# A change to a kernel

A Trainium2 kernel in raw Bass. Each change is traced through the code before it is run; then its result is given, and at the end why.

## The inputs

From the reference program:

~~~python
kernel_name = 'mk_prb_d1_jaxref_r4_10e0ce'
~~~

The reference program's inputs, by name, type and shape:

~~~text
L0_attn_x: float32 [2, 2048, 256]
L0_attn_W_in: float32 [256, 1024]
L0_attn_conv_w: float32 [512, 4]
L0_attn_conv_b: float32 [512]
L0_attn_W_x: float32 [512, 96]
L0_attn_W_dt: float32 [64, 512]
L0_attn_b_dt: float32 [512]
L0_attn_A_log: float32 [512, 16]
L0_attn_D: float32 [512]
L0_attn_W_out: float32 [512, 256]
L0_ffn_ln1_g: float32 [256]
L0_ffn_ln1_b: float32 [256]
L0_ffn_ln2_g: float32 [256]
L0_ffn_ln2_b: float32 [256]
L0_ffn_wq: float32 [256, 256]
L0_ffn_bq: float32 [256]
L0_ffn_wk: float32 [256, 256]
L0_ffn_bk: float32 [256]
L0_ffn_wv: float32 [256, 256]
L0_ffn_bv: float32 [256]
L0_ffn_wo: float32 [256, 256]
L0_ffn_bo: float32 [256]
L0_ffn_gate_w: float32 [256, 8]
L0_ffn_gate_b: float32 [8]
L0_ffn_w1: float32 [8, 256, 1024]
L0_ffn_b1: float32 [8, 1024]
L0_ffn_w2: float32 [8, 1024, 256]
L0_ffn_b2: float32 [8, 256]
~~~

## The kernel

This version passes the check below. Parts that the changes do not touch are left out, as marked.

~~~python
from contextlib import ExitStack
import concourse.bass as bass
from concourse import mybir
ALU = mybir.AluOpType
ACT = mybir.ActivationFunctionType
AX = mybir.AxisListType
F32 = mybir.dt.float32
BF16 = mybir.dt.bfloat16
I32 = mybir.dt.int32
F32R = mybir.dt.float32r
ds = bass.ds
P = 128
BANK = 512
EPS = 1e-5
HEADS = 16
HD = 16
GH = 4
VW = HD + 1
STACK = 3 * HD
HALF = P // 2
Q_PARTS = [0, 0, 1]
K_PARTS = [0, 1, 0]
MT = 256
SUMS_KEPT = 28
class Place:
    def __init__(self, nc, ctx, phase):
        self.nc, self.ctx, self.phase = nc, ctx, phase
    def sb(self, name, shape, dt=F32):
        return self.ctx.enter_context(self.nc.sbuf_tensor(f"{self.phase}_{name}", shape, dt))
    def ps(self, name, shape, dt=F32):
        return self.ctx.enter_context(self.nc.psum_tensor(f"{self.phase}_{name}", shape, dt))
    def sem(self, name):
        return self.ctx.enter_context(self.nc.semaphore(f"{self.phase}_{name}"))
class Chain:
    def __init__(self, eng, sem):
        self.eng, self.sem, self.base, self.n = eng, sem, 0, 0
# ... lines 37 to 62 left out
def phase_project(nc, x, g1, b1, wq, bq, wk, bk, wv, bv, xnT_d, parts_d, v_d, mv1, rstd1, mamba_in, mamba_w, conv_w, bc_d, first, batches):
    T, C = x.shape
    KC = C // P
    TG = BANK // P
    NCH = T // BANK
    NB = NCH // batches
    PAD = xnT_d.shape[2] - BANK
    RX = 3
    with ExitStack() as ctx:
# ... lines 72 to 77 left out
        WC, WZ, WX, CBI = mamba_w[0], mamba_w[1], mamba_w[2], mamba_w[5]
        XT, XS, E, DR, GT = first
        TAPS, DI = conv_w.shape
        JT, R, N2 = DI // P, DR.shape[0] - bc_d.shape[1], bc_d.shape[1]
# ... lines 82 to 95 left out
        VS = [m.sb(f"vs{s}", [P, TG, HEADS, VW]) for s in range(2)]
# ... lines 97 to 100 left out
        id_ready = m.sem("id_ready")
        ones_ready = m.sem("ones_ready")
# ... lines 103 to 132 left out
        with nc.Block() as block:
            @block.gpsimd
            def _(pool):
# ... lines 136 to 148 left out
                def value_bias(c):
                    pool.wait_ge(v_sb, TG * (c + 1))
                    v = VS[c % 2][:, :, :, 0:HD]
                    pool.tensor_tensor(v, v, BV[:, :].rearrange("p (h d) -> p h d", d=HD).unsqueeze(1)
                                       .to_broadcast([P, TG, HEADS, HD]), ALU.add).then_inc(v_done, 1)
# ... lines 154 to 159 left out
                def tap(n):
                    k, a = divmod(n, TAPS)
                    a = TAPS - 1 - a
                    pool.tensor_tensor(WC[:, k, a, :], WC[:, k, 0, :], CW[:, a, :], ALU.mult).then_inc(wc_done, 1)
# ... lines 164 to 175 left out
            def _(sp):
# ... lines 177 to 182 left out
                for dst, src in ((G, g1), (B, b1)):
                    sp.dma_start(dst[:, :], src).then_inc(w_in, 16)
                sp.dma_start(WC[:, :, 0, :], mamba_in[0]).then_inc(mamba_ld, 16)
                for dst, src in zip(mamba_w[1:], mamba_in[1:]):
                    sp.dma_start(dst, src).then_inc(mamba_ld, 16)
                sp.dma_start(CW[:, :, :], conv_w.rearrange("(o k) d -> o k d", o=1).to_broadcast([P, TAPS, DI])
                             ).then_inc(mamba_ld, 16)
                sp.wait_ge(ones_ready, 1)
# ... lines 191 to 206 left out
                def store_values(c):
                    sp.wait_ge(v_done, c + 1)
                    b, cb = divmod(c, NB)
                    sp.dma_start(v_d[b, cb * BANK:(cb + 1) * BANK, :].rearrange("(t p) x -> p t x", p=P),
                                 VS[c % 2][:, :, :, :].rearrange("p t h x -> p t (h x)")).then_inc(v_out[c % 2], 16)
                def load_first(s):
                    sp.dma_start(XT[s][:, :, :], xnT_d[s, :, :].rearrange("(k p) t -> p k t", p=P)).then_inc(xt_ld, 16)
                for c in range(NCH):
                    if c == 3:
                        sp.wait_ge(none_out, 16 * batches)
# ... lines 217 to 227 left out
                sp.dma_start(bc_d[0, :, :], DR[R:R + N2, :]).then_inc(xt_ld, 16)
# ... lines 229 to 234 left out
                sp.wait_ge(none_out, 16 * batches)
            @block.tensor
            def _(pe):
# ... lines 238 to 283 left out
                pe.wait_ge(id_ready, 2)
# ... lines 285 to 303 left out
                def gate_first(n, j):
                    into(n, [(WZ[:, k, j * P:(j + 1) * P], XT[0][:, k, PAD:PAD + BANK]) for k in range(KC)])
# ... lines 306 to 312 left out
                into(2, [(WX[:, j, :], XS[:, j, :]) for j in range(JT)], R + N2)
# ... lines 314 to 316 left out
            def _(act):
# ... lines 318 to 337 left out
                def copy_values(c):
                    if c >= 2:
                        act.wait_ge(v_out[c % 2], 16 * (c // 2))
                    for t in range(TG):
                        act.wait_ge(v_ps, TG * c + t + 1)
                        act.copy(VS[c % 2][:, t, :, 0:HD], pV[t % 2][:, 0:C].rearrange("p (h d) -> p h d", d=HD)
# ... lines 344 to 348 left out
                act.wait_ge(ones_ready, 3)
# ... lines 350 to 362 left out
                def conv_silu(half):
                    rows = slice(2 * half, 2 * half + 2)
# ... lines 365 to 369 left out
                for j in range(JT):
                    act.wait_ge(qk_ps, 4 * NCH + j + 1)
                    act.activation(E[:, j, :], pQ[j % 2][:, :], ACT.Identity, bias=CBI[:, j:j + 1]).then_inc(qk_hi, 1)
# ... lines 373 to 383 left out
            def _(dve):
                dve.memset(NONE[:, :, :], 0.0).then_inc(ones_ready, 1)
                for n in range(2):
                    dve.memset(VS[n][:, :, :, HD:VW], 1.0).then_inc(ones_ready, 1)
                chain = Chain(dve, norm_s)
                def first_norm(c):
                    mv = mv1[:, c * TG:(c + 1) * TG, :]
# ... lines 391 to 398 left out
                def second_norm(c):
                    mv, r = mv1[:, c * TG:(c + 1) * TG, :], rstd1[:, c * TG:(c + 1) * TG]
# ... lines 401 to 408 left out
                def scaled_rows(c):
# ... lines 410 to 412 left out
                    dve.sem_inc(r2_done, 1)
# ... lines 414 to 443 left out
                for c in range(NCH):
# ... lines 445 to 449 left out
                        second_norm(c + 2)
                    low(c, 2)
                    low(c, 3)
                    if c + 1 < NCH:
# ... lines 454 to 460 stand in the diff
    KT = L // P
    QT = BANK // P
    GC = GH * HD
    NG = batches * HEADS // GH
    NI = NG * QC
    RING = 4
    NX = 3
    NSM = GH * QT * QC
    SM_KT = NSM // KT
    NRED = NSM + KT
    PAIRS = GH // 2
    MROWS = 2
    STACK_M = STACK + MROWS
    LOADS = 13
    LEAD = 6 * SM_KT
    MROW_IN = 16 * MROWS * (P // 32)
    NIDS = ids_d.shape[0] // P
    WO, GW, GBI, G2, B2, XN, XB, INVA, OT0 = kept
    NCH, TG, C = len(XN), BANK // P, XN[0].shape[2]
# ... lines 480 to 488 stand in the diff
        MN = m.sb("mn", [P, GH * QT])
        MS = m.sb("ms", [P, MROWS, GH * QT], F32R)
        MT = [m.sb(f"mt{n}", [P, 32]) for n in range(2)]
        MOB = m.sb("mob", [P, TG, C])
        BO = m.sb("bo", [P, C])
        SS = m.sb("ss", [SUMS_KEPT * GH, BANK])
# ... lines 495 to 499 left out
        ops_in = [m.sem(f"ops_in{s}") for s in range(RING)]
        mrow_in = [m.sem(f"mrow_in{s}") for s in range(RING)]
        ones_ready = m.sem("ones_ready")
# ... lines 503 to 527 left out
        def blocks(n):
            first = n + (n + SM_KT // 2 - 1) // SM_KT
            count = 2 if n % SM_KT == SM_KT // 2 else 1
            return [(first + a, a, BANK // count) for a in range(count)]
        def order(n):
            pair, rest = divmod(n, 2 * QT * QC)
            qt, rest = divmod(rest, 2 * QC)
            part, h = divmod(rest, 2)
            return pair, qt, part, h
# ... lines 537 to 543 left out
        with nc.Block() as block:
            @block.sync
            def _(sp):
                def load(i, s):
                    g, qc, slot, _ = where(i, s)
                    for a in range(3):
                        if a == 2:
                            sp.wait_ge(ones_ready, 2 * slot + 2)
                        for h in range(2):
                            rows = slice(h * HALF + a * HD, h * HALF + (a + 1) * HD)
                            sp.dma_start(QS[slot][rows, :, :].bitcast(F32),
                                         parts_d[0, Q_PARTS[a]][ds(g * GC, GC), qc * BANK:(qc + 1) * BANK]
                                         .rearrange("(n h c) t -> h c n t", h=2, c=HD)[h]
                                         ).then_inc(ops_in[slot], 16)
                            sp.dma_start(KS[slot][rows, :, :].bitcast(F32),
                                         parts_d[1, K_PARTS[a]][ds(g * GC, GC), :]
                                         .rearrange("(n h c) t -> h c n t", h=2, c=HD)[h]
                                         ).then_inc(ops_in[slot], 16)
                    b, gb = divmod(g, HEADS // GH)
                    sp.dma_start(VS[slot][:, :, :, :].rearrange("p k h x -> p k (h x)"),
                                 v_d[b, :, gb * GH * VW:(gb + 1) * GH * VW].rearrange("(k p) x -> p k x", p=P)
                                 ).then_inc(ops_in[slot], 16)
                def max_rows(i, s):
                    _, _, slot, _ = where(i, s)
                    sp.wait_ge(m_turned, i * RING + (s + 1))
                    for a in range(MROWS):
                        rows = QS[slot][STACK + a:STACK + a + HALF + 1:HALF, :, :].bitcast(F32).rearrange(
                            "h p (t g i) -> h (p t) g i", g=P // 32, i=32)
                        j = a * 2 * PAIRS * QT
                        for g in range(P // 32):
                            sp.dma_start(rows[:, :, g, :], MT[s % 2][g * 32 + j:g * 32 + j + 2 * PAIRS * QT, :]
# ... lines 575 to 581 stand in the diff
                sp.dma_start(ids_d.rearrange("(p n) o -> p (n o)", p=P), FILLI[:, :]).then_inc(ids_out, 16)
                def body(i, s, left):
                    if left >= 3:
                        sp.wait_ge(pv_done, i * (RING * KT) + (s * KT + 2))
                        load(i, s + 3)
                    if left >= 1:
                        max_rows(i, s + 1)
                    if left == 3:
                        for n in range(2):
                            sp.wait_ge(o_out[n], 16 * (SUMS_KEPT // 2 + 2))
                        sp.dma_start(SS[:, :], oraw_d[0:SUMS_KEPT].rearrange("i (h r) q -> (i h) r q", r=P // GH)[:, HD, :]
                                     ).then_inc(sums_in, 16)
                    if left == 0:
                        sp.wait_ge(inverted, 1)
                        sp.dma_start(rs_d[0:SUMS_KEPT * GH, :], SS[:, :]).then_inc(inv_out, 16)
                        sp.wait_ge(inv_out, 16)
                        for g in range(HEADS // GH):
                            first = g * QC
                            sp.dma_start(INVA[g * GH:(g + 1) * GH, :, :],
                                         rs_d[first * GH:(first + QC) * GH, :].rearrange("(c h) q -> h c q", h=GH)
                                         ).then_inc(inv_out, 16)
                            raw = oraw_d[first].rearrange("(h r) q -> h r q", r=P // GH)
                            half = slice((g % 2) * GC, (g % 2 + 1) * GC)
                            sp.dma_start(OT0[half, g // 2, :], raw[:, 0:HD, :]).then_inc(inv_out, 16)
                    sp.wait_ge(o_sb, i * RING + (s + 3))
                    sp.dma_start(oraw_d[ds(i * RING + s, 1), :, :].rearrange("i p q -> p (i q)"),
                                 OE[s % 2][:, :]).then_inc(o_out[s % 2], 16)
                bodies(sp, body)
                sp.wait_ge(inv_out, 16 + 32 * (HEADS // GH))
                sp.wait_ge(ids_out, 16)
                for n in range(2):
# ... lines 613 to 619 stand in the diff
                for dst, src in ((WO[:, :, :], wo.rearrange("(k p) n -> p k n", p=P)), (BO[:, :], bcast_rows(bo, P)),
                                 (GW[:, :, :], gate_w.rearrange("(k p) n -> p k n", p=P)),
                                 (GBI[:, :], bcast_rows(gate_b, P)), (G2[:, :], g2), (B2[:, :], b2)):
                    pool.dma_start(dst, src).then_inc(w_in, 16)
                pool.wait_ge(w_in, 16 * 6)
# ... lines 625 to 632 left out
                def rows_in(c):
                    pool.wait_ge(pv_done, (3 * c + 2) * KT)
                    rows = slice(c * BANK, (c + 1) * BANK)
                    for dst, src in ((XB[c], x), (MOB, mo_d)):
                        pool.dma_start(dst[:, :, :], src[rows, :].rearrange("(t p) c -> p t c", p=P)).then_inc(x_in, 16)
                    pool.wait_ge(x_in, 32 * (c + 1))
                    mean = mv1[:, c * TG:(c + 1) * TG, 0].unsqueeze(2).to_broadcast([P, TG, C])
                    rstd = rstd1[:, c * TG:(c + 1) * TG].unsqueeze(2).to_broadcast([P, TG, C])
# ... lines 641 to 654 left out
            def _(pe):
                def scores_max(i, s, n0, n1):
                    _, _, slot, use = where(i, s)
                    for n in range(n0, n1):
                        pair, qt, part, h = order(n)
                        rows = slice(h * HALF, h * HALF + STACK)
                        if n == 0:
                            pe.wait_ge(ops_in[slot], use * (16 * LOADS) + 16 * LOADS)
                        for e, a, width in blocks(n):
                            if s > 0 or e >= NX:
                                pe.wait_ge(x_max, i * (RING * NRED) + (s * NRED + freed(s, e)))
                            keys = part * BANK + a * width
                            pe.matmul(pX[bank(s, e)][:, 0:width], QS[slot][rows, pair, qt * P:(qt + 1) * P],
                                      KS[slot][rows, pair, keys:keys + width], start=True, stop=True).then_inc(x_ps, 1)
                def scores(i, s, kt, pair):
# ... lines 670 to 672 left out
                    z = s * 2 * KT + kt * 2 + pair
                    pe.wait_ge(p_sb, i * (RING * 2 * KT) + (z + 1))
                    for h in range(2):
                        rows = slice(h * HALF, h * HALF + STACK_M)
                        mm = pe.matmul(pS[pair][:, h, :], KS[slot][rows, pair, kt * P:(kt + 1) * P],
                                       QS[slot][rows, pair, :], start=True, stop=True)
                    mm.then_inc(s_ps, 1)
                def values(i, s, kt):
                    pe.wait_ge(p_sb, i * (RING * 2 * KT) + (s * 2 * KT + kt * 2 + 4))
                    if kt == 0:
                        pe.wait_ge(o_sb, i * RING + (s + 2))
                    for h in range(GH):
                        mm = pe.matmul(pO[32 * h:32 * h + VW, :], VS[s][:, kt, h, :],
                                       PR[2 * (kt % 2) + h // 2][:, h % 2, :],
                                       start=(kt == 0), stop=(kt == KT - 1))
                    mm.then_inc(pv_done, 1)
                pe.sem_inc(pv_done, 2)
                scores_max(0, 0, 0, NSM)
                scores_max(0, 1, 0, LEAD)
                pe.wait_ge(ones_ready, 2 * RING)
# ... lines 693 to 700 left out
                def body(i, s, left):
                    for kt in range(KT):
                        n = kt * SM_KT
                        ahead = [(i, s, kt + 1)] if kt + 1 < KT else [(i, s + 1, 0)] if left >= 1 else []
# ... lines 705 to 712 left out
            def _(act):
                def copy_out(i, s):
                    n = (s - 1) % 2
                    act.wait_ge(o_out[n], i * (16 * RING // 2) + (16 * ((s - 1) // 2) + 32))
                    act.wait_ge(pv_done, i * (RING * KT) + (s * KT + 2))
                    act.copy(OE[n][:, :], pO[:, :]).then_inc(o_sb, 1)
                act.sem_inc(p_sb, 2)
                act.wait_ge(o_sb, 1)
                def body(i, s, left):
                    for kt in range(KT):
                        act.wait_ge(pv_done, i * (RING * KT) + (s * KT + kt + 1))
                        for pair in range(2):
                            act.wait_ge(s_ps, i * (RING * 2 * KT) + (s * 2 * KT + kt * 2 + pair + 1))
                            act.activation(PR[2 * (kt % 2) + pair][:, :, :], pS[pair][:, :, :], ACT.Exp,
                                           scale=HD ** -0.5).then_inc(p_sb, 1)
# ... lines 728 to 732 left out
            def _(dve):
# ... lines 734 to 737 left out
                chain.step(dve.memset(FILL[:, :], float(nobody)))
                dve.tensor_copy(FILLI[:, :], FILL[:, :]).then_inc(filled, 1)
                for slot in range(RING):
                    dve.sem_inc(mrow_in[slot], MROW_IN)
                def maxima(i, s, n0, n1):
                    for n in range(n0, n1):
                        pair, qt, part, h = order(n)
                        if n == 0 and i * RING + s >= 2:
                            dve.wait_ge(m_found, 2 * (i * RING + s) - 3)
                        col = ((h * PAIRS + pair) * QT + qt) * QC + part
# ... lines 748 to 772 left out
                        maxima(i, s + 2, 0, SM_KT)
                    if left >= 1:
                        turned(i, s + 1)
                    if left >= 2:
                        maxima(i, s + 2, SM_KT, LEAD)
# ... lines 778 to 788 stand in the diff
    KC, JT = C // P, DI // P
    NCH = T // BANK
    CB = NCH // batches
    QN = 4
    NQ = N // QN
    TAPS = WC.shape[2]
    PAD = TAPS - 1
    UNITS = NQ * JT
    SCANS = UNITS * QN
# ... lines 798 to 800 left out
    assert NCH % 2 == 0 and CB % 2 == 0 and NQ == 4 and JT == 4 and KC == 2 and TAPS == QN and DI == QN * P
    with ExitStack() as ctx:
        m = Place(nc, ctx, "mamba")
        MK = m.sb("mk", [P, (NCH + 1) * QN])
        ident = m.sb("ident", [P, P])
# ... lines 806 to 813 stand in the diff
        H = [m.sb(f"h{n}", [P, QN, BANK]) for n in range(2)]
        G = [m.sb(f"g{n}", [P, QN, BANK]) for n in range(2)]
        MO = [m.sb(f"mo{n}", [P, 2, C]) for n in range(2)]
        pY = [m.ps(f"pY{j}", [P, BANK]) for j in range(JT)]
        pA = [m.ps(f"pA{n}", [P, BANK]) for n in range(2)]
        pP = [m.ps(f"pP{n}", [P, BANK]) for n in range(2)]
        id_ready = m.sem("id_ready")
# ... lines 821 to 839 left out
        da_done = m.sem("da_done")
        db_done = m.sem("db_done")
        scanned = m.sem("scanned")
        hc_done = m.sem("hc_done")
        y_done = m.sem("y_done")
# ... lines 845 to 850 stand in the diff
        def bank(par, place):
            return pP[(par + place) % 2]
        with nc.Block() as block:
            @block.sync
            def _(sp):
                def load_x(c, s):
                    sp.dma_start(XT[s][:, :, :], xnT_d[ds(c, 1), :, :].rearrange("o (k p) t -> p (o k) t", p=P)
                                 ).then_inc(xt_in[s], 16)
                def load_rows(c, q, n, done):
                    rows = bc_d[ds(c, 1), n * N + q * QN:n * N + (q + 1) * QN, :]
# ... lines 861 to 863 left out
                def load_b(c, q):
                    if q == 0:
                        sp.wait_ge(bc_out, c * 16 + 16)
                    sp.wait_ge(db_done, c * UNITS + (q * JT + JT))
                    load_rows(c, q, 0, b_in)
                def load_c(c, q):
                    sp.wait_ge(hc_done, c * UNITS + (q * JT + JT))
                    load_rows(c, q, 1, c_in)
                def store_mo(c, n):
                    sp.wait_ge(w_sb, c * 2 + (n + 1))
                    sp.dma_start(mo_d[ds(c * BANK + n * 2 * P, 2 * P), :].rearrange("(t p) c -> p t c", p=P),
                                 MO[n][:, :, :]).then_inc(mo_out[n], 16)
                def store_bc(c, use):
                    sp.wait_ge(p_sb, use + 1)
                    sp.dma_start(bc_d[ds(c, 1), :, :].rearrange("c n t -> (c n) t"), DR[R:R + 2 * N, :]
                                 ).then_inc(bc_out, 16)
                for s in range(2):
                    sp.sem_inc(xt_in[s], 16)
                sp.sem_inc(bc_out, 16)
# ... lines 883 to 888 stand in the diff
                        sp.wait_ge(p_ps, c * USES + USES)
# ... lines 890 to 895 stand in the diff
                        for n in range(2):
                            store_mo(c - 1, n)
                    if not last:
                        store_bc(c + 1, c * USES + (USES + WXU))
                        load_b(c + 1, 0)
                        load_c(c + 1, 0)
                        load_b(c + 1, 1)
                    else:
                        for n in range(2):
                            store_mo(c, n)
# ... lines 906 to 911 stand in the diff
                make_identity(pool, ident, id_ready)
                def carry(c, unit, buf):
                    q, j = divmod(unit, JT)
                    pool.tensor_tensor(HS[:, j, q * QN:(q + 1) * QN], H[buf][:, :, BANK - 1],
                                       MK[:, ds((c + 1) * QN, QN)], ALU.mult)
                def add_steps(c, s2, half, src, n):
                    rows = slice(2 * half, 2 * half + 2)
# ... lines 919 to 924 left out
                    pool.dma_start(DT[s2][:, rows, :], src[:, rows, :], accum_op=ALU.add).then_inc(dt_sum[half], 16)
                def body(c, u, s, first, last, more):
                    for k in range(UNITS):
                        q, j = divmod(k, JT)
                        pool.wait_ge(hc_done, c * UNITS + (k + 7))
                        if k >= 2:
                            carry(c, k - 2, k % 2)
                        elif not first:
                            carry(c - 1, UNITS - 2 + k, k % 2)
                        if k == 0 or k == 2:
                            pool.wait_ge(u_done, c * 2 + (1 + k // 2))
                        if j == 0:
                            pool.wait_ge(b_in[q % 2], c * 32 + (16 * (q // 2) + 16))
# ... lines 938 to 943 stand in the diff
                            add_steps(c, 1 - s, 0, U[1 - s], 1)
                        if k == 13 and not last:
                            add_steps(c, 1 - s, 1, E, 0)
                        if k == 14 and not last:
                            add_steps(c, 1 - s, 0, LN, 2)
                            add_steps(c, 1 - s, 1, U[1 - s], 1)
# ... lines 950 to 955 left out
            def _(act):
                act.activation(AN[:, :, :], AN[:, :, :], ACT.Exp).then_inc(a_exp, 1)
                for n in range(2):
                    act.sem_inc(mo_out[n], 16)
                def conv_out(use, place, par, j):
                    act.wait_ge(p_ps, use + 1)
                    act.activation(E[:, j, :], bank(par, place)[:, :], ACT.Identity, bias=CBI[:, j:j + 1]
# ... lines 963 to 966 left out
                def conv_silu(use, half):
                    rows = slice(2 * half, 2 * half + 2)
# ... lines 969 to 977 left out
                def dt_in(use, place, par, s2, j):
                    act.wait_ge(p_ps, use + 1)
                    act.activation(E[:, j, :], bank(par, place)[:, :], ACT.Abs, bias=BDT[:, j:j + 1])
                    act.activation(DT[s2][:, j, :], bank(par, place)[:, :], ACT.Relu, bias=BDT[:, j:j + 1]
                                   ).then_inc(p_sb, 1)
                def soft_first(use, half):
                    rows = slice(2 * half, 2 * half + 2)
# ... lines 985 to 987 left out
                    act.activation(U[0][:, rows, :], E[:, rows, :], ACT.Identity, bias=1.0
                                   ).then_inc(soft_e, 1)
                def soft_exp(use, half):
                    rows = slice(2 * half, 2 * half + 2)
                    act.wait_ge(p_sb, use + 1)
                    act.activation(E[:, rows, :], E[:, rows, :], ACT.Exp, scale=-1.0).then_inc(soft_e, 1)
                def soft_one(c, s2, half):
                    rows = slice(2 * half, 2 * half + 2)
                    act.wait_ge(soft_e, c * 6 + (3 * half - 1))
                    act.activation(U[s2][:, rows, :], E[:, rows, :], ACT.Identity, bias=1.0
                                   ).then_inc(soft_e, 1)
                def soft_lost(c, s2, half):
                    rows = slice(2 * half, 2 * half + 2)
                    act.wait_ge(soft_e, c * 6 + 3 * half)
                    act.activation(U[s2][:, rows, :], U[s2][:, rows, :], ACT.Identity, bias=1.0, scale=-1.0
                                   ).then_inc(soft_e, 1)
                def soft_log(half):
                    rows = slice(2 * half, 2 * half + 2)
                    act.activation(LN[:, rows, :], E[:, rows, :], ACT.Ln, bias=1.0).then_inc(soft_done, 1)
                def steps_ready(c, half, first):
                    if first:
# ... lines 1009 to 1016 left out
                def decay(c, s, k, n):
                    q, j = divmod(k, JT)
                    act.wait_ge(scanned, c * SCANS + (k * QN + n + 1))
                    act.activation(pA[n % 2][:, :], DT[s][:, j, :], ACT.Exp,
                                   scale=AN[:, j, q * QN + n:q * QN + n + 1]).then_inc(da_done, 1)
                act.sem_inc(p_sb, FIRST)
                act.sem_inc(xs_done, 2)
                act.sem_inc(gt_done, 1)
# ... lines 1025 to 1030 left out
                def body(c, u, s, first, last, more):
                    use = c * USES + USES
                    s2 = 1 - s
                    for k in range(UNITS):
                        if k == 0 or k == 2:
                            steps_ready(c, k // 2, first)
                        decay(c, s, k, 0)
                        decay(c, s, k, 1)
                        if k == 1 and first:
                            conv_out(use + X0, 0, s2, 0)
                        if k == (1 if first else 0) and not last:
# ... lines 1042 to 1052 left out
                        if k == 7 and not first:
# ... lines 1054 to 1089 left out
            def _(pe):
# ... lines 1091 to 1123 left out
                pe.sem_inc(y_done, 2)
                pe.sem_inc(p_ps, FIRST)
# ... lines 1126 to 1136 left out
                def body(c, u, s, first, last, more):
                    use = c * USES + USES
                    s2 = 1 - s
                    for k in range(UNITS):
# ... lines 1141 to 1144 left out
                        pe.wait_ge(hc_done, c * UNITS + (k + 9))
# ... lines 1146 to 1209 left out
            def _(dve):
# ... lines 1211 to 1215 left out
                def less_lost(half):
# ... lines 1217 to 1219 left out
                    dve.tensor_tensor(LN[:, rows, :], LN[:, rows, :], U[0][:, rows, :], ALU.subtract).then_inc(lost_s, 1)
                def plus_relu(half):
                    rows = slice(2 * half, 2 * half + 2)
                    dve.wait_ge(lost_s, 2 * half + 2)
                    dve.tensor_tensor(DT[0][:, rows, :], DT[0][:, rows, :], LN[:, rows, :], ALU.add).then_inc(dt_done, 1)
# ... lines 1225 to 1233 left out
                def gated(c, s, j):
                    if j == 0:
                        dve.wait_ge(gt_done, c + 1)
                    dve.wait_ge(y_done, c * UNITS + (UNITS - JT + j + 3))
                    dve.tensor_tensor(GT[s][:, j, :], pY[j][:, :], GT[s][:, j, :], ALU.mult).then_inc(z_done, 1)
                dve.sem_inc(scanned, 2)
                dve.sem_inc(hc_done, 8)
                dve.sem_inc(z_done, JT)
# ... lines 1242 to 1248 left out
                dve.tensor_scalar(AN[:, :, :], AN[:, :, :], -1.0, None, ALU.mult).then_inc(ready_s, 1)
                dve.wait_ge(id_ready, 2)
# ... lines 1251 to 1259 left out
                def body(c, u, s, first, last, more):
                    for k in range(UNITS):
                        q, j = divmod(k, JT)
                        for n in range(QN):
                            if n == 0:
                                dve.wait_ge(db_done, c * UNITS + (k + 9))
# ... lines 1266 to 1277 left out
                        dve.wait_ge(y_done, c * UNITS + (k + 1))
                        dve.wait_ge(scanned, c * SCANS + (k * QN + QN + 2))
                        dve.tensor_tensor(G[k % 2][:, :, :], H[k % 2][:, :, :], BQ[q % 2][:, 1, :, :], ALU.mult
                                          ).then_inc(hc_done, 1)
# ... lines 1282 to 1286 left out
def phase_route(nc, kept, oraw_d, rs_d, ids_d, hn_d, base_d, TE, TR, batches):
    WO, GW, GBI, G2, B2, XN, XB, INVA, OT0 = kept
    T, C = hn_d.shape
    KC, TG = C // P, BANK // P
    NCH = T // BANK
    NB = NCH // batches
    NE = GW.shape[2]
    NTL = TE.shape[1]
    GB = HEADS // GH
    ITEMS = oraw_d.shape[0]
    RING = 4
# ... lines 1298 to 1300 left out
    with ExitStack() as ctx:
# ... lines 1302 to 1324 left out
        JT, TEF, TRF, LOC = (m.sb(n, [P, NTL]) for n in ("jt", "tef", "trf", "loc"))
# ... lines 1326 to 1331 left out
        id_ready = m.sem("id_ready")
# ... lines 1333 to 1357 left out
        with nc.Block() as block:
            @block.sync
            def _(sp):
                def load_o(c):
                    b, cb = divmod(c, NB)
                    for k in range(KC):
                        for g in range(2):
                            raw = oraw_d[b * GB * NB + (2 * k + g) * NB + cb].rearrange("(h r) q -> h r q", r=P // GH)
                            half = slice(g * GH * HD, (g + 1) * GH * HD)
                            sp.dma_start(OT[c][half, k, :], raw[:, 0:HD, :]).then_inc(o_in[c % RING], 16)
                def load_inverses(b, g):
                    first = (b * GB + g) * NB
# ... lines 1370 to 1383 left out
                for c in range(NCH):
# ... lines 1385 to 1393 left out
                    sp.dma_start(base_d[rows, :].rearrange("(t p) c -> p t c", p=P), XB[c][:, :, :]).then_inc(base_out, 16)
# ... lines 1395 to 1398 left out
            def _(pool):
                make_identity(pool, ident, id_ready)
                pool.memset(SEL[:, :, :], 1.0).then_inc(id_ready, 1)
                pool.wait_ge(id_ready, 3)
                pool.affine_select(out=SEL[:, :, :], in_=SEL[:, :, :], compare_op=ALU.is_gt, fill=0.0, base=1,
                                   pattern=[[P, KC], [1, P]], channel_multiplier=-HD).then_inc(id_ready, 1)
                pool.wait_ge(id_ready, 4)
                pool.affine_select(out=SEL[:, :, :], in_=SEL[:, :, :], compare_op=ALU.is_gt, fill=0.0, base=HD,
                                   pattern=[[-P, KC], [-1, P]], channel_multiplier=HD).then_inc(id_ready, 1)
# ... lines 1408 to 1433 left out
            def _(pe):
                def spread(c):
                    if c >= 1:
                        pe.wait_ge(scaled, c)
                    if c == NB:
                        pe.wait_ge(inv_in, 16 * (GB * (batches - 1) - 1))
# ... lines 1440 to 1480 left out
                pe.wait_ge(id_ready, 5)
# ... lines 1482 to 1602 left out
def phase_experts(nc, w1, b1, w2, b2, ids_d, hn_d, base_d, out, G2, B2, TE, TR):
    E, C, F = w1.shape
    T = hn_d.shape[0]
# ... lines 1606 to 1609 left out
    with ExitStack() as ctx:
# ... lines 1611 to 1625 left out
        id_ready = m.sem("id_ready")
# ... lines 1627 to 1641 left out
        with nc.Block() as block:
            @block.sync
            def _(sp):
# ... lines 1645 to 1650 left out
                def load_w(j):
# ... lines 1652 to 1666 left out
                    sp.dma_start(BB[s][:, :], b2[ds(e, 1), :].to_broadcast([P, C])).then_inc(w2_in[s], 16)
# ... lines 1668 to 1677 left out
            def _(pool):
                make_identity(pool, ident, id_ready)
                def gather(j):
# ... lines 1681 to 1687 left out
                    for dst, src, done in ((XR, hn_d, x_in), (BX, base_d, base_in)):
                        for t in range(TT):
                            pool.indirect_dma_start(out=dst[n][:, t, :], out_offset=None, in_=src,
                                                    in_offset=bass.IndirectOffsetOnAxis(ap=ID[j % RI][:, t:t + 1], axis=0),
                                                    bounds_check=T - 1, oob_is_err=False).then_inc(done[n], 16)
                def scatter(j):
                    pool.wait_ge(y_sb, j + 1)
                    for t in range(TT):
                        pool.indirect_dma_start(out=out, out_offset=bass.IndirectOffsetOnAxis(
                            ap=ID[j % RI][:, t:t + 1], axis=0), in_=YO[j % 2][:, t, :], in_offset=None,
                            bounds_check=T - 1, oob_is_err=False).then_inc(y_out[j % 2], 16)
# ... lines 1699 to 1707 left out
            def _(pe):
# ... lines 1709 to 1718 left out
                pe.wait_ge(id_ready, 2)
# ... lines 1720 to 1796 left out
def build(nc, a, out, batches):
    x = a["x"]
    T, C = x.shape
    L = T // batches
    NCH = T // BANK
    E = a["w1"].shape[0]
    N2 = a["w_x"].shape[1] - a["w_dt"].shape[0]
    NTL = T // MT + E - 1
    def scratch(name, shape, dt=F32):
        return nc.dram_tensor(name, shape, dt).ap()
    xnT_d = scratch("xnT_d", [NCH + 1, C, a["conv_w"].shape[0] - 1 + BANK])
    parts_d = scratch("parts_d", [2, 2, batches * C, L])
    v_d = scratch("v_d", [batches, L, HEADS * VW])
    bc_d = scratch("bc_d", [NCH, N2, BANK])
    mo_d = scratch("mo_d", [T, C])
    oraw_d = scratch("oraw_d", [batches * HEADS // GH * (L // BANK), P, BANK])
    rs_d = scratch("rs_d", [batches * HEADS * (L // BANK), BANK])
    hn_d = scratch("hn_d", [T, C])
    base_d = scratch("base_d", [T, C])
    ids_d = scratch("ids_d", [E * T + E * MT, 1], I32)
    with ExitStack() as norms:
# ... lines 1818 to 1831 stand in the diff
        JT = DI // P
        N = a["a_log"].shape[1] // JT
        WC = m.sb("wc", [P, KC, TAPS, DI])
        WZ = m.sb("wz", [P, KC, DI])
        WX = m.sb("wx", [P, JT, R + 2 * N])
        WDT = m.sb("wdt", [R, DI])
        WOUT = m.sb("wout", [P, JT, C])
        CBI = m.sb("cb", [P, JT])
        BDT = m.sb("bdt", [P, JT])
        AN = m.sb("an", [P, JT, N])
        DS = m.sb("ds", [P, JT])
        places = (WC[:, :, 0, :], WZ[:, :, :], WX[:, :, :], WDT[:, :], WOUT[:, :, :], CBI[:, :], BDT[:, :], AN[:, :, :],
                  DS[:, :])
        sources = (a["w_in"][:, 0:DI].rearrange("(k p) n -> p k n", p=P),
                   a["w_in"][:, DI:2 * DI].rearrange("(k p) n -> p k n", p=P),
                   a["w_x"].rearrange("(k p) n -> p k n", p=P), a["w_dt"],
                   a["w_out"].rearrange("(k p) n -> p k n", p=P), a["conv_b"], a["b_dt"],
                   a["a_log"].rearrange("p (j n) -> p j n", j=JT), a["d_skip"])
        PAD = TAPS - 1
        XT = [m.sb(f"xt{s}", [P, KC, PAD + BANK]) for s in range(2)]
        XS = m.sb("xs", [P, JT, BANK])
        E1 = m.sb("e", [P, JT, BANK])
        DR = m.sb("dr", [R + 2 * N, BANK])
        GT0 = m.sb("gt0", [P, JT, BANK])
# ... lines 1856 to 1862 stand in the diff
        B2 = m.sb("b2", [P, C // P])
        TE = m.sb("te", [P, NTL], I32)
        TR = m.sb("tr", [P, NTL], I32)
        with ExitStack() as rows:
            m = Place(nc, rows, "rows")
            WO = m.sb("wo", [P, C // P, C])
            GW = m.sb("gw", [P, C // P, E])
            GBI = m.sb("gb", [P, E])
            XN = [m.sb(f"xn{c}", [P, BANK // P, C]) for c in range(NCH)]
            XB = [m.sb(f"xb{c}", [P, BANK // P, C]) for c in range(NCH)]
# ... lines 1873 to 1879 stand in the diff
def lay_out(inputs):
    import numpy as np
    def whole(a):
        return np.ascontiguousarray(a)
    def tiles(a):
# ... lines 1885 to 1889 left out
    mamba = {n: t[f"L0_attn_{k}"] for n, k in (("w_in", "W_in"), ("w_x", "W_x"), ("w_dt", "W_dt"),
                                               ("w_out", "W_out"))}
    mamba["conv_w"] = whole(t["L0_attn_conv_w"].reshape(t["L0_attn_W_out"].shape[0], -1).T)
    mamba |= {n: tiles(t[f"L0_attn_{k}"]) for n, k in (("conv_b", "conv_b"),
                                                       ("b_dt", "b_dt"), ("a_log", "A_log"), ("d_skip", "D"))}
    ffn = {n: t[f"L0_ffn_{n}"] for n in ("wq", "wk", "wv", "bv", "wo",
                                         "bo", "gate_w", "gate_b", "w1", "w2", "b2")}
# ... lines 1897 to 1899 left out
    return {"x": whole(x.reshape(-1, x.shape[-1]))} | {k: whole(v) for k, v in (mamba | ffn).items()}
# ... lines 1901 to 1903 left out
    shape = inputs["L0_attn_x"].shape
# ... lines 1905 to 1912 left out
~~~

## The check

Each version is built for the chip and then run in the instruction-level simulator with its race detector on. The run must end, and the outputs must be finite and agree with the reference within bounds. A version can fail by a data race, a semaphore race, a deadlock, NaN or inf, wrong values, a read of memory that it has not written, or a refusal by the build. The simulator fills memory that was never written with NaN and refuses most reads of bytes that still belong to an earlier tile.

## Change 1, to the kernel above

~~~diff
--- before.py
+++ after.py
@@ -454,7 +454,7 @@
                         copy_turned(c + 1)
                     if c + 2 < NCH:
                         scaled_rows(c + 2)
-def phase_attention(nc, parts_d, v_d, oraw_d, rs_d, ids_d, nobody, x, mv1, rstd1, mo_d, wo, bo, g2, b2, gate_w, gate_b,
+def phase_attention(nc, first_item, parts_d, v_d, oraw_d, rs_d, ids_d, nobody, x, mv1, rstd1, mo_d, wo, bo, g2, b2, gate_w, gate_b,
                     kept, batches):
     L = parts_d.shape[3]
     QC = L // BANK
@@ -480,9 +480,10 @@
     assert RING % QC == 0 and NI % RING == 0 and SM_KT * KT == NSM
     with ExitStack() as ctx:
         m = Place(nc, ctx, "attn")
-        KS = [m.sb(f"ks{s}", [P, PAIRS, L], F32R) for s in range(RING)]
-        QS = [m.sb(f"qs{s}", [P, PAIRS, BANK], F32R) for s in range(RING)]
-        VS = [m.sb(f"vs{s}", [P, KT, GH, VW]) for s in range(RING)]
+        KS0, QS0, VS0 = first_item[:3]
+        KS = [KS0] + [m.sb(f"ks{s}", [P, PAIRS, L], F32R) for s in range(1, RING)]
+        QS = [QS0] + [m.sb(f"qs{s}", [P, PAIRS, BANK], F32R) for s in range(1, RING)]
+        VS = [VS0] + [m.sb(f"vs{s}", [P, KT, GH, VW]) for s in range(1, RING)]
         PR = [m.sb(f"pr{n}", [P, 2, BANK]) for n in range(4)]
         OE = [m.sb(f"oe{n}", [P, BANK]) for n in range(2)]
         MX = [m.sb(f"mx{n}", [P, NSM, 2]) for n in range(2)]
@@ -575,7 +576,8 @@
                                          ).then_inc(mrow_in[slot], 16)
                 for n in range(2):
                     sp.sem_inc(o_out[n], 32)
-                for s in range(3):
+                sp.sem_inc(ops_in[0], 16 * LOADS)
+                for s in range(1, 3):
                     load(0, s)
                 max_rows(0, 0)
                 sp.wait_ge(filled, 4)
@@ -613,7 +615,8 @@
                     sp.wait_ge(o_out[n], 16 * (NI // 2 + 2))
             @block.gpsimd
             def _(pool):
-                for s in range(RING):
+                pool.sem_inc(ones_ready, 2)
+                for s in range(1, RING):
                     for h in range(2):
                         pool.memset(KS[s][h * HALF + 32:h * HALF + HALF, :, :].bitcast(F32), 1.0).then_inc(ones_ready, 1)
                         pool.wait_ge(ones_ready, 2 * s + h + 1)
@@ -778,11 +781,12 @@
                 bodies(dve, body)
                 dve.wait_ge(sums_in, 16)
                 dve.reciprocal(SS[:, :], SS[:, :]).then_inc(inverted, 1)
-def phase_mamba(nc, xnT_d, weights, first_chunk, bc_d, mo_d, batches):
+def phase_mamba(nc, xnT_d, weights, first_chunk, first_item, parts_d, v_d, bc_d, mo_d, batches):
     C = xnT_d.shape[1]
     T = mo_d.shape[0]
     WC, WZ, WX, WDT, WOUT, CBI, BDT, AN, DS = weights
     XT, XS, E, DR, GT0 = first_chunk
+    KS0, QS0, VS0, DTA, UA = first_item
     DI = WZ.shape[2]
     N = AN.shape[2]
     R = WDT.shape[0]
@@ -806,8 +810,8 @@
         DIAG = m.sb("diag", [P, JT, P])
         HS = m.sb("hs", [P, JT, N])
         GT = [GT0, m.sb("gt1", [P, JT, BANK])]
-        DT = [m.sb(f"dt{s}", [P, JT, BANK]) for s in range(2)]
-        U = [m.sb(f"u{s}", [P, JT, BANK]) for s in range(2)]
+        DT = [DTA, m.sb("dt1", [P, JT, BANK])]
+        U = [UA, m.sb("u1", [P, JT, BANK])]
         LN = m.sb("ln", [P, JT, BANK])
         BQ = [m.sb(f"bq{n}", [P, 2, QN, BANK]) for n in range(2)]
         DB = [m.sb(f"db{n}", [P, QN, BANK]) for n in range(2)]
@@ -845,6 +849,7 @@
         z_done = m.sem("z_done")
         mo_out = [m.sem(f"mo_out{n}") for n in range(2)]
         steps_s = m.sem("steps")
+        ops0_in = m.sem("ops0_in")
         def bodies(eng, body):
             for c in range(NCH):
                 body(c, c // 2, c % 2, c == 0, c == NCH - 1, c + 2 < NCH)
@@ -883,6 +888,18 @@
                 load_b(0, 0)
                 load_c(0, 0)
                 load_b(0, 1)
+                def load_item():
+                    sp.wait_ge(hc_done, (NCH - 1) * UNITS + 9)
+                    sp.wait_ge(id_ready, 3)
+                    for a in range(3):
+                        for h in range(2):
+                            rows = slice(h * HALF + a * HD, h * HALF + (a + 1) * HD)
+                            for part, dst in ((parts_d[0, Q_PARTS[a]][0:GH * HD, 0:BANK], QS0),
+                                              (parts_d[1, K_PARTS[a]][0:GH * HD, :], KS0)):
+                                sp.dma_start(dst[rows, :, :].bitcast(F32), part.rearrange("(n h c) t -> h c n t", h=2, c=HD)[h]
+                                             ).then_inc(ops0_in, 16)
+                    sp.dma_start(VS0[:, :, :, :].rearrange("p k h x -> p k (h x)"),
+                                 v_d[0, :, 0:GH * VW].rearrange("(k p) x -> p k x", p=P)).then_inc(ops0_in, 16)
                 def body(c, u, s, first, last, more):
                     load_c(c, 1)
                     if more:
@@ -890,6 +907,8 @@
                         load_x(c + 2, s)
                     load_b(c, 2)
                     load_c(c, 2)
+                    if last:
+                        load_item()
                     load_b(c, 3)
                     load_c(c, 3)
                     if not first:
@@ -906,6 +925,7 @@
                 bodies(sp, body)
                 for n in range(2):
                     sp.wait_ge(mo_out[n], 16 * NCH + 16)
+                sp.wait_ge(ops0_in, 16 * 13)
             @block.gpsimd
             def _(pool):
                 pool.sem_inc(db_done, 8)
@@ -938,6 +958,8 @@
                         pool.tensor_tensor(DB[k % 2][:, :, :], BQ[q % 2][:, 0, :, :],
                                            U[s][:, j, :].unsqueeze(1).to_broadcast([P, QN, BANK]), ALU.mult
                                            ).then_inc(db_done, 1)
+                        if k == 3 and last:
+                            pool.memset(KS0[:, :, :].bitcast(F32), 1.0).then_inc(id_ready, 1)
                         if k == 11 and not last:
                             add_steps(c, 1 - s, 0, E, 0)
                         if k == 12 and not last:
@@ -1818,14 +1840,22 @@
         m = Place(nc, norms, "norm1")
         mv1 = m.sb("meanvar", [P, T // P, 2])
         rstd1 = m.sb("rstd", [P, T // P])
-        build_layers(nc, a, out, batches, (xnT_d, parts_d, v_d, bc_d, mo_d, oraw_d, rs_d, hn_d, base_d, ids_d), mv1, rstd1)
-def build_layers(nc, a, out, batches, scratches, mv1, rstd1):
+        build_layers(nc, a, out, batches, (xnT_d, parts_d, v_d, bc_d, mo_d, oraw_d, rs_d, hn_d, base_d, ids_d), mv1, rstd1, norms)
+def build_layers(nc, a, out, batches, scratches, mv1, rstd1, norms):
     xnT_d, parts_d, v_d, bc_d, mo_d, oraw_d, rs_d, hn_d, base_d, ids_d = scratches
     x = a["x"]
     T, C = x.shape
     NCH = T // BANK
     E = a["w1"].shape[0]
     NTL = T // MT + E - 1
+    L = T // batches
+    carry = norms.enter_context(ExitStack())
+    m = Place(nc, carry, "item0")
+    with ExitStack() as halves:
+        shared = Place(nc, halves, "mamba")
+        DTA, UA = (shared.sb(n, [P, a["w_out"].shape[0] // P, BANK]) for n in ("dt0", "u0"))
+    first_item = (m.sb("ks", [P, GH // 2, L], F32R), m.sb("qs", [P, GH // 2, BANK], F32R), m.sb("vs", [P, L // P, GH, VW]),
+                  DTA, UA)
     with ExitStack() as held:
         m = Place(nc, held, "held")
         KC, TAPS, DI, R = C // P, a["conv_w"].shape[0], a["w_out"].shape[0], a["w_dt"].shape[0]
@@ -1856,7 +1886,7 @@
         first = (XT, XS, E1, DR, GT0)
         phase_project(nc, x, a["ln1_g"], a["ln1_b"], a["wq"], a["bq"], a["wk"], a["bk"], a["wv"], a["bv"],
                       xnT_d, parts_d, v_d, mv1, rstd1, sources, (WC,) + places[1:], a["conv_w"], bc_d, first, batches)
-        phase_mamba(nc, xnT_d, (WC, WZ, WX, WDT, WOUT, CBI, BDT, AN, DS), first, bc_d, mo_d, batches)
+        phase_mamba(nc, xnT_d, (WC, WZ, WX, WDT, WOUT, CBI, BDT, AN, DS), first, first_item, parts_d, v_d, bc_d, mo_d, batches)
     with ExitStack() as ctx:
         m = Place(nc, ctx, "kept")
         G2 = m.sb("g2", [P, C // P])
@@ -1873,7 +1903,7 @@
             INVA = m.sb("inv", [HEADS, NCH // batches, BANK])
             OT0 = m.sb("ot", [P, C // P, BANK])
             kept = WO, GW, GBI, G2, B2, XN, XB, INVA, OT0
-            phase_attention(nc, parts_d, v_d, oraw_d, rs_d, ids_d, T, x, mv1, rstd1, mo_d, a["wo"], a["bo"],
+            phase_attention(nc, first_item, parts_d, v_d, oraw_d, rs_d, ids_d, T, x, mv1, rstd1, mo_d, a["wo"], a["bo"],
                             a["ln2_g"], a["ln2_b"], a["gate_w"], a["gate_b"], kept, batches)
             phase_route(nc, kept, oraw_d, rs_d, ids_d, hn_d, base_d, TE, TR, batches)
         phase_experts(nc, a["w1"], a["b1"], a["w2"], a["b2"], ids_d, hn_d, base_d, out, G2, B2, TE, TR)
~~~

### Trace

1. Hunks in order.
   - `phase_attention` gains `first_item`.
   - `KS`, `QS` and `VS` take slot 0 from it and allocate slots 1..3.
   - Attention's `sp` adds `16 * LOADS` to `ops_in[0]` and loads only items 1 and 2.
   - Attention's `pool` adds 2 to `ones_ready` and fills only slots 1..3.
   - `phase_mamba` gains arguments; `DT[0]` and `U[0]` become `DTA` and `UA`.
   - A new semaphore `ops0_in`; a new `load_item`, called in the last chunk after `load_c(c, 2)`; an end wait of `16 * 13`.
   - `pool` fills `KS0` at `k == 3 and last`, incrementing `id_ready`.
   - `build_layers` allocates `dt0` and `u0` in `halves`, leaves it, then allocates `ks`, `qs`, `vs` in `carry`. Three calls are adapted.

2. What do `dt0` and `u0` share after `halves` closes? With a stack allocator the next tensors reuse their bytes. `JT == 4` is asserted, so each is 4*512*4 = 8192 bytes and the pair is 16384. `KS0` is 2*L*4 bytes, so L matters. If L were 1024, the three new tiles would take 8192 + 4096 + 2176 = 14464 bytes, and `WC` would begin inside `u0`.

3. Finding L. `SS` is filled from items 0..27 at `left == 3` in the final ring, before item NI-4 is stored, so NI = 32. NI is `batches * 4 * QC`, so `batches * QC` = 8 = NCH. The route phase waits `16 * (GB * (batches - 1) - 1)`, leaving one group out. The four items absent from `SUMS_KEPT` are one group only when QC = 4. That points to batches = 2 and L = 2048. `KS0` is then 16384 bytes, exactly the two halves; `QS0` (4096) and `VS0` (16*4*17*4 = 4352) lie past `u0`. The printed shapes support this by inference, not by a line that states L.

4. Space in mamba, since its buffers are printed (R is 64, from `L0_attn_W_dt` [64, 512]).
   - norm1: 256 + 128 = 384.
   - held: 16384 + 4096 + 1536 + 2048 + 4096 + 304 + 8240 + 8192 + 8192 + 2048 + 8192 = 63328.
   - mamba: MK 144, ident 512, DIAG 2048, HS 256, then GT1, DT1, U1, LN 32768, BQ 32768, DB, H, G 49152, MO 4096, giving 121744.
   - item0: 24832.
   - Total: 210288 bytes. The Trainium skill gives about 208 KiB usable, so about 2.5 KiB remains. A larger R costs 16 bytes each and still fits.
   - Attention only moves tiles. Project, route and experts grow by 24832 bytes; their sums cannot be formed.

5. Who uses `DT[0]` and `U[0]` when `pool` overwrites them? The last chunk is c = 7, s = 1, so its decay and `DB` read `DT[1]` and `U[1]`. Before unit 3 `pool` executes `pool.wait_ge(hc_done, c * UNITS + (k + 7))` = 112 + 10 = 122. `dve.sem_inc(hc_done, 8)` seeds 8, so 114 units are done: all of chunk 6 and two of chunk 7.
   - ACT reads `DT[0]` in `decay` and increments `da_done`. The DVE scan lines that use that result are left out, but `scanned` and the G multiply follow them.
   - Pool's reads of `U[0]` increment `db_done`, and DVE has `dve.wait_ge(db_done, c * UNITS + (k + 9))` before each unit.
   Both are behind `hc_done`, so the overwrite is ordered after chunk 6's readers.

6. Can preparation for a next chunk write `DT[0]` or `U[0]` in chunk 7? The printed `add_steps` calls have `not last`, and the ACT block at k = 0 has `and not last`. The block `if k == 7 and not first` is left out after its head; it does run in the last chunk. Its body is not visible. Gate work writes `GT[s]`, but whether a temporary is used there stays unseen.

7. `load_item` by numbers. `sp.wait_ge(hc_done, 7 * 16 + 9)` = 121 is already passed, since `load_c(c, 2)` waited 112 + 12 = 124. Then `sp.wait_ge(id_ready, 3)`: `make_identity` gives 2 (other phases wait 2 for it, and route counts its next as 3), and the memset gives the third. That increment sits on the memset, so it signals landed bytes. The twelve part DMAs follow the fill; no load can be overwritten by ones.

8. Could `sp` and `pool` hold each other? Pool's unit 3 needs `b_in` for q = 0 and `hc_done` 122. Neither depends on `load_item` or on the later `load_b(c, 3)`. Moreover `load_b(c, 2)` already waits for `db_done` 124, four real `DB` results of chunk 7, the last of which is just before the memset. The wait can only last as long as the fill, and no cycle forms.

9. Shapes and count. `part[0:64, :]` rearranged by `(n h c)` with h = 2, c = 16 gives n = 2, so `[h]` is [16, 2, t], matching `dst[rows, :, :]`: t = 512 for `QS0` and 2048 for `KS0`. `VS0` viewed as [128, 16, 68] matches the v_d slice of `GH * VW` = 68 columns. Loads: 3*2*2 + 1 = 13, equal to `LOADS`. One semaphore covers thirteen DMAs, but only the complete 208 is waited for, so the Trainium skill's warning on partial DMA counts is respected. `parts_d` and `v_d` were written in the project phase; its closing waits are partly left out.

10. Contents of slot 0. The loads write rows 0..47 and 64..111. `KS0` rows 48, 49, 112 and 113, which `STACK_M` = 50 reads, keep 1.0 from the fill. Those `QS0` rows come from `max_rows(0, 0)`, which is retained. `scores_max` reads only 48 rows per half. No unwritten byte is read. GpSimd memset to SBUF is legal.

11. Attention counts. `ones_ready`: 2 from `sem_inc`; the fill for s = 1, h = 0 makes 3 and waits `2 * s + h + 1` = 3; s = 3, h = 1 makes 8, meeting PE's `2 * RING`. `load(0, 1)` waits 4. `ops_in[0]` is 208 for use 0; item 4 adds 208, and PE waits 416 for use 1. Item 4's load into slot 0 comes only after `pv_done` reaches KT + 2 in `body(0, 1)`, so use 0 has finished with its operands.

12. Names and lifetime. `mamba_dt0` and `mamba_u0` do not collide with `dt1` and `u1`. The handles are used after their context closed; the bytes stay reserved through `carry`, and DT and U are written before being read. Whether the builder objects to such a handle is not shown.

13. Weighing. No printed line yields a failure. The riskiest access is the fill of `KS0` over `DT[0]` and `U[0]`, closed by `pool.wait_ge(hc_done, c * UNITS + (k + 7))`. Residual doubt: the inferred L, the margin of about 2.5 KiB and growth elsewhere, and the unseen block at k = 7. The forecast is a pass.

Verdict before the run: it passes the check (chance of passing: 80 in 100).

### Result

The version passed the check. It also gave the right result on a Trainium2 chip.

## Why change 1 passed

A near version failed with a data race:

~~~text
RaceCondition: Serialization hazard (Pool instruction with Q7 core 2 writing SBUF partitions 32-47 then Pool instruction with Q7 core 0 writing SBUF partitions 32-47): the earlier instruction is Pool instruction #313 and engine Pool is only synchronized with Pool instructions through #309 when the current instruction issues; two Q7 cores both reading, or both writing, the same 16 SBUF partitions at the same time can corrupt data and hang the Pool engine (seen on trn2 hardware). Make the Pool engine wait for the earlier instruction's completion before it issues the current one.
Earlier instruction:
[cut]
~~~

From that version to this one:

~~~diff
--- before.py
+++ after.py
@@ -891,7 +891,6 @@
                 def load_item():
                     sp.wait_ge(hc_done, (NCH - 1) * UNITS + 9)
+                    sp.wait_ge(id_ready, 3)
                     for a in range(3):
-                        if a == 2:
-                            sp.wait_ge(id_ready, 4)
                         for h in range(2):
                             rows = slice(h * HALF + a * HD, h * HALF + (a + 1) * HD)
@@ -960,7 +959,6 @@
                                            U[s][:, j, :].unsqueeze(1).to_broadcast([P, QN, BANK]), ALU.mult
                                            ).then_inc(db_done, 1)
-                        if k in (3, 5) and last:
-                            rows = slice((k // 4) * HALF + 32, (k // 4) * HALF + HALF)
-                            pool.memset(KS0[rows, :, :].bitcast(F32), 1.0).then_inc(id_ready, 1)
+                        if k == 3 and last:
+                            pool.memset(KS0[:, :, :].bitcast(F32), 1.0).then_inc(id_ready, 1)
                         if k == 11 and not last:
                             add_steps(c, 1 - s, 0, E, 0)
~~~

The easiest break is the new fill of `KS0` on Pool. The passing version writes it once, over all 128 partitions: `pool.memset(KS0[:, :, :].bitcast(F32), 1.0).then_inc(id_ready, 1)`. Its start partition is 0, like the full-height `DB` multiplies around it, so each Q7 core keeps the same 16 partitions throughout.

The near version filled `rows = slice((k // 4) * HALF + 32, (k // 4) * HALF + HALF)`, that is 32–63 at `k == 3` and 96–127 at `k == 5`. Cores are counted from the operand's start, so core 0 served 32–47 in the first fill, while core 2 serves 32–47 in a full-height instruction. The message names exactly that: core 2 writing 32–47, then core 0 writing 32–47, with Pool synchronized only through #309 while the earlier one is #313. Likely the pair is the unit 3 `DB` multiply and the first half fill; the message as printed does not name the lines.

The deciding rule comes from the message; the GPSIMD page supports it in that consecutive Pool instructions are not a barrier between cores.

The full fill also covers rows 0–47 and 64–111, which the loads overwrite. `sp.wait_ge(id_ready, 3)` ahead of every load orders that.

Old readers of `DT[0]` and `U[0]` are held off by `pool.wait_ge(hc_done, c * UNITS + (k + 7))`.

The trace in hindsight. The trace did not reach the Q7 core hazard: step 10 closed the fill with "GpSimd memset to SBUF is legal", true but without comparing start partitions with the preceding `DB` multiply. Steps 5 and 7 decided the rest: 122 less the seed of 8 leaves 114 units, and all loads follow the fill.

Step 3 inferred L = 2048, step 4 guessed R = 16, and steps 5, 6 and 9 leaned on left-out lines. The result settles the space doubt, the unseen block at `k == 7` and the handles used after `halves` closed, for this build and simulation; the chip run gave the right result too. It does not by itself prove L.

To carry over. When a memset or other Pool compute instruction is added beside others on Pool, compare start partitions: a different start moves partitions to another Q7 core and needs a wait on the earlier instruction's completion.
